# A change to a kernel

A Trainium2 kernel in Tile. Each change is traced through the code before it is run; then its result is given, and at the end why.

## The inputs

From the reference program:

~~~python
kernel_name = 'mk_adaln_d1_jaxref_r8_c929d4'
~~~

The reference program's inputs, by name, type and shape:

~~~text
L0_attn_x: float32 [16, 256, 128]
L0_attn_ln1_w: float32 [128]
L0_attn_Wq: float32 [128, 128]
L0_attn_Wk: float32 [128, 128]
L0_attn_Wv: float32 [128, 128]
L0_attn_rel_bias: float32 [32, 16]
L0_attn_scale: float32 [16]
L0_attn_Wo: float32 [128, 128]
L0_attn_ln2_w: float32 [128]
L0_attn_W1: float32 [128, 512]
L0_attn_W2: float32 [512, 128]
L0_ffn_gate_w: float32 [32, 128]
L0_ffn_w1: float32 [32, 128, 96]
L0_ffn_w3: float32 [32, 128, 96]
L0_ffn_w2: float32 [32, 96, 128]
L0_ffn_e_bias: float32 [32]
L0_c: float32 [16, 128]
L0_wmod: float32 [128, 768]
~~~

## The kernel

This version passes the check below. Lines that stand in the diff are not repeated here, as marked.

~~~python
from contextlib import ExitStack
import concourse.bass as bass
import concourse.tile as tile
from concourse import mybir
from concourse.masks import make_identity
from concourse._compat import with_exitstack
F32 = mybir.dt.float32
F32R = mybir.dt.float32r
AF = mybir.ActivationFunctionType
ALU = mybir.AluOpType
AX = mybir.AxisListType
P = 128
LN_EPS = 1e-5
RMS_EPS = 1e-6
KQ_EPS = 1e-6
# ... lines 16 to 21 stand in the diff
    los = list(range(exact))
    for b in range(exact, n_buckets):
        d = exact
        while d**exact < ratio ** (b - exact) * exact**exact:
            d += 1
        los.append(d)
    his = los[1:] + [longest]
    return [(lo, min(hi, longest)) for lo, hi in zip(los, his)]
@with_exitstack
def adaln_block(
    ctx: ExitStack,
    tc: tile.TileContext,
    x: bass.AP,
    ln1_w: bass.AP,
    Wq: bass.AP,
    Wk: bass.AP,
    Wv: bass.AP,
    rel_bias: bass.AP,
    scale: bass.AP,
    Wo: bass.AP,
    ln2_w: bass.AP,
    W1: bass.AP,
    W2: bass.AP,
    gate_w: bass.AP,
    w1: bass.AP,
    w3: bass.AP,
    w2: bass.AP,
    e_bias: bass.AP,
    c: bass.AP,
    wmod: bass.AP,
    out: bass.AP,
):
    nc = tc.nc
    B, S, E = x.shape
    H = scale.shape[0]
    D = E // H
    NB = rel_bias.shape[0]
    HID = W1.shape[1]
    NH = HID // P
    NE, _, I = w1.shape
    JE, IB = 4, 32
    NEG, NIB = NE // JE, I // IB
    BG = 2
    NG = B // BG
    TS = S // P
    NT = BG * TS
    T = BG * S
    HG = 4
    NHG = H // HG
    VW = 32
    GL = 3 * P - 1
    xf = x.rearrange("b s e -> (b s) e")
    of = out.rearrange("b s e -> (b s) e")
# ... lines 75 to 86 stand in the diff
    setup = ctx.enter_context(ExitStack())
    once = setup.enter_context(tc.tile_pool(name="once", bufs=1))
    def load_x(g):
        t = io.tile([P, NT, E], F32, tag="x", name="x_sb")
        nc.sync.dma_start(out=t, in_=xf[g * T : (g + 1) * T, :].rearrange("(i p) e -> p i e", p=P))
        return t
# ... lines 93 to 154 stand in the diff
    nc.vector.tensor_scalar(sc, sc, 0.5, None, ALU.mult)
    pt = misc()
    nc.tensor.transpose(pt[:, :B], sc, ident[:B, :B])
    scT = once.tile([P, B], F32, name="scT")
    nc.vector.tensor_copy(scT, pt[:, :B])
    def clamp_gain(dst, src, name):
        sign = once.tile(list(src.shape), F32, name=f"sign_{name}")
        nc.vector.tensor_scalar(sign, src, 0.0, 2.0, ALU.is_ge, ALU.mult)
        size = once.tile(list(src.shape), F32, name=f"size_{name}")
        nc.vector.tensor_scalar(size, src, -1.0, None, ALU.mult)
        nc.vector.tensor_tensor(size, size, src, ALU.max)
        nc.vector.tensor_scalar(size, size, 0.25, None, ALU.max)
        nc.vector.scalar_tensor_tensor(dst, sign, -1.0, size, ALU.add, ALU.mult)
    mod_a = once.tile([B, 3, E], F32, name="mod_a")
    pt = misc()
    nc.tensor.matmul(pt[:B, : 3 * E], scT, wmod_sb[:, : 3 * E], start=True, stop=True)
    nc.vector.tensor_copy(mod_a.rearrange("b k e -> b (k e)"), pt[:B, : 3 * E])
    nc.vector.tensor_scalar(mod_a[:, 1, :], mod_a[:, 1, :], 1.0, None, ALU.add)
    clamp_gain(mod_a[:, 2, :], mod_a[:, 2, :], "a")
    mod_d = dram.tile([NG, BG * 3 * E], F32, name="mod_d")
# ... lines 175 to 220 stand in the diff
        nc.gpsimd.tensor_tensor(r, r, minus_half, ALU.pow)
        return r
    def ln_stats(src, name):
        s6 = st.tile([P, NT, 6], F32, tag=f"s6_{name}", name=f"s6_{name}")
        mv = st.tile([P, NT, 2], F32, tag=f"mv_{name}", name=f"mv_{name}")
        for i in range(NT):
            nc.vector.bn_stats(s6[:, i, :], src[:, i, :])
            nc.vector.bn_aggr(mv[:, i, :], s6[:, i, :])
        return mv, rsqrt(mv[:, :, 1], LN_EPS, [P, NT], name)
    def mean_square_r(src, name):
        ss = st.tile([P, NT], F32, tag=f"ss_{name}", name=f"ss_{name}")
        for i in range(NT):
            sq = st.tile([P, E], F32, tag="sq_junk", name="sq_junk")
            nc.scalar.activation(sq, src[:, i, :], AF.Square, scale=E**-0.5, accum_out=ss[:, i : i + 1])
        return rsqrt(ss, RMS_EPS, [P, NT], name)
    def transposed(src):
        pt = misc()
# ... lines 238 to 255 stand in the diff
                h[:, i, :], x_sb[:, i, :], mv[:, i, 0:1], mod[:, b, 1, :], ALU.subtract, ALU.mult
            )
# ... lines 258 to 270 stand in the diff
                pt[:, : 3 * E], hT[:, i * P : (i + 1) * P], wqkv.rearrange("p n e -> p (n e)"), start=True, stop=True
            )
            nc.scalar.activation(
# ... lines 274 to 456 stand in the diff
        s = st.tile([P, NT, NE], F32, tag="s", name="s")
        sf = s.rearrange("p i e -> p (i e)")
# ... lines 459 to 468 stand in the diff
        nc.vector.memset(top[:, :, TOPK:], PAD)
# ... lines 470 to 476 stand in the diff
        tot = st.tile([P, NT], F32, tag="tot", name="tot")
        nc.vector.tensor_reduce(tot, sel_s, AX.X, ALU.add)
# ... lines 479 to 504 stand in the diff
        def product(w, eg, n, name):
            (wh, wl), (hh, hl) = w, h2
            p = ps_g.tile([P, T], F32, tag="pg", name=name)
            nc.tensor.matmul(p, wl[:, eg, n, :], hh, start=True, stop=False)
            nc.tensor.matmul(p, wh[:, eg, n, :], hl, start=False, stop=False)
            nc.tensor.matmul(p, wh[:, eg, n, :], hh, start=False, stop=True)
            return p
        def down():
            k, a = late.pop(0)
# ... lines 514 to 556 stand in the diff
        due[n] = next(streams[n], 1e9)
_INS = [
    "L0_attn_x", "L0_attn_ln1_w", "L0_attn_Wq", "L0_attn_Wk", "L0_attn_Wv", "L0_attn_rel_bias",
    "L0_attn_scale", "L0_attn_Wo", "L0_attn_ln2_w", "L0_attn_W1", "L0_attn_W2", "L0_ffn_gate_w",
    "L0_ffn_w1", "L0_ffn_w3", "L0_ffn_w2", "L0_ffn_e_bias", "L0_c", "L0_wmod",
]
_OUTS = [((16, 256, 128), "float32")]
def kernel(**inputs):
    import numpy as _np
    import concourse.bacc as _bacc
    import concourse.tile as _tile
    from concourse import mybir as _mybir
    from concourse.bass_utils import run_bass_kernel_spmd as _run
    nc = _bacc.Bacc("TRN2", target_bir_lowering=False, num_devices=1)
    arrays, args = {}, []
    for name in _INS:
        a = _np.ascontiguousarray(inputs[name])
        arrays[f"in_{name}_dram"] = a
        args.append(nc.dram_tensor(f"in_{name}_dram", a.shape, _mybir.dt.from_np(a.dtype), kind="ExternalInput").ap())
    for i, (shape, dtype) in enumerate(_OUTS):
        dt = _mybir.dt.from_np(_np.dtype(dtype))
        args.append(nc.dram_tensor(f"out_{i}_dram", shape, dt, kind="ExternalOutput").ap())
    with _tile.TileContext(nc) as tc:
        adaln_block(tc, *args)
    r = _run(nc, [arrays], core_ids=[0])
    got = tuple(r.results[0][f"out_{i}_dram"] for i in range(len(_OUTS)))
    return got[0]
~~~

## The check

Each version is built for the chip and then run in the instruction-level simulator with its race detector on. The run must end, and the outputs must be finite and agree with the reference within bounds. A version can fail by a data race, a semaphore race, a deadlock, NaN or inf, wrong values, a read of memory that it has not written, or a refusal by the build. The simulator fills memory that was never written with NaN and refuses most reads of bytes that still belong to an earlier tile. Tile gives a tile its slot at its first write; tiles of one tag take their slots in the order in which the code first writes them, while other ready work may be reordered; a deadlock over slots is found when the kernel is built.

## Change 1, to the kernel above

~~~diff
--- before.py
+++ after.py
@@ -16,6 +16,11 @@
 TOPK = 4
 PAD = -3.3e38
 TAKEN = -3.0e38
+PAR = dict(
+    misc=2, psc=2, pg=2, pe=6, sv=2, cb=4, a=6, late=3, nf=47.0, nb=19.0, ne=28.0, lag_b=1.0, lag_e=1.5,
+    lf=1.0, lb=0.5, le=1.0,
+    prep0=0.3, prep=0.03,
+)
 def bucket_ranges(n_buckets, max_distance, longest):
     exact = n_buckets // 2
     ratio = max_distance // exact
@@ -75,12 +80,14 @@
     const = ctx.enter_context(tc.tile_pool(name="const", bufs=1))
     dram = ctx.enter_context(tc.tile_pool(name="dram", bufs=1, space=bass.MemoryType.DRAM))
     dram2 = ctx.enter_context(tc.tile_pool(name="dram2", bufs=2, space=bass.MemoryType.DRAM))
-    io = ctx.enter_context(tc.tile_pool(name="io", bufs=3))
+    io = ctx.enter_context(tc.tile_pool(name="io", bufs=4))
     wk = ctx.enter_context(tc.tile_pool(name="wk", bufs=1))
     st = ctx.enter_context(tc.tile_pool(name="st", bufs=1))
-    ps_m = ctx.enter_context(tc.tile_pool(name="ps_m", bufs=2, space=bass.MemoryType.PSUM))
-    ps_s = ctx.enter_context(tc.tile_pool(name="ps_s", bufs=1, space=bass.MemoryType.PSUM))
-    ps_g = ctx.enter_context(tc.tile_pool(name="ps_g", bufs=3, space=bass.MemoryType.PSUM))
+    pp = ctx.enter_context(tc.tile_pool(name="pp", bufs=2))
+    ps_m = ctx.enter_context(tc.tile_pool(name="ps_m", bufs=PAR["misc"], space=bass.MemoryType.PSUM))
+    ps_s = ctx.enter_context(tc.tile_pool(name="ps_s", bufs=PAR["psc"], space=bass.MemoryType.PSUM))
+    ps_v = ctx.enter_context(tc.tile_pool(name="ps_v", bufs=1, space=bass.MemoryType.PSUM))
+    ps_g = ctx.enter_context(tc.tile_pool(name="ps_g", bufs=PAR["pg"], space=bass.MemoryType.PSUM))
     ps_o = ctx.enter_context(tc.tile_pool(name="ps_o", bufs=1, space=bass.MemoryType.PSUM))
     def misc():
         return ps_m.tile([P, 512], F32, tag="misc", name="misc")
@@ -93,62 +100,36 @@
     c_sb = once.tile([B, E], F32, name="c_sb")
     nc.sync.dma_start(out=c_sb, in_=c)
     wmod_sb = once.tile([P, 6 * E], F32, name="wmod_sb")
-    nc.sync.dma_start(out=wmod_sb, in_=wmod)
+    nc.sync.dma_start(out=wmod_sb[:, : 3 * E], in_=wmod[:, : 3 * E])
     xs = {0: load_x(0)}
+    ln1_col = const.tile([P, 1], F32, name="ln1_col")
+    nc.sync.dma_start(out=ln1_col, in_=ln1_w.rearrange("(e o) -> e o", o=1))
+    wqkv = const.tile([P, 3, E], F32, name="wqkv")
+    for n, w in enumerate((Wq, Wk, Wv)):
+        nc.sync.dma_start(out=wqkv[:, n, :], in_=w)
     rb_sb = once.tile([NB, H], F32, name="rb_sb")
     nc.sync.dma_start(out=rb_sb, in_=rel_bias)
     scale_col = once.tile([H, 1], F32, name="scale_col")
     nc.sync.dma_start(out=scale_col, in_=scale.rearrange("(h o) -> h o", o=1))
     scale_bc = const.tile([P, H], F32, name="scale_bc")
     nc.sync.dma_start(out=scale_bc, in_=scale.partition_broadcast(P))
-    ln1_col = const.tile([P, 1], F32, name="ln1_col")
-    nc.sync.dma_start(out=ln1_col, in_=ln1_w.rearrange("(e o) -> e o", o=1))
-    ln2_col = const.tile([P, 1], F32, name="ln2_col")
-    nc.sync.dma_start(out=ln2_col, in_=ln2_w.rearrange("(e o) -> e o", o=1))
-    wqkv = const.tile([P, 3, E], F32, name="wqkv")
-    for n, w in enumerate((Wq, Wk, Wv)):
-        nc.sync.dma_start(out=wqkv[:, n, :], in_=w)
-    wo_sb = const.tile([P, E], F32, name="wo_sb")
-    nc.sync.dma_start(out=wo_sb, in_=Wo)
-    w1a_sb = const.tile([P, HID], F32, name="w1a_sb")
-    nc.sync.dma_start(out=w1a_sb, in_=W1)
-    w2a_sb = const.tile([P, NH, E], F32, name="w2a_sb")
-    nc.sync.dma_start(out=w2a_sb, in_=W2.rearrange("(n p) e -> p n e", p=P))
-    gate_sb = once.tile([NE, E], F32, name="gate_sb")
-    nc.sync.dma_start(out=gate_sb, in_=gate_w)
-    ebias_bc = const.tile([P, NE], F32, name="ebias_bc")
-    nc.sync.dma_start(out=ebias_bc, in_=e_bias.partition_broadcast(P))
     ident = const.tile([P, P], F32, name="ident")
     make_identity(nc, ident)
+    staged = {}
+    SE = 8
+    def load_w13(k):
+        for name, w in (("w1", w1), ("w3", w3)):
+            staged[name, k] = once.tile([P, SE, I], F32, tag="staged", name=f"{name}_staged", bufs=6)
+            nc.gpsimd.dma_start(out=staged[name, k], in_=w[k : k + SE].rearrange("e h i -> h e i"))
+    for k in range(0, 3 * SE, SE):
+        load_w13(k)
     def filled(shape, value, name, pool=const):
         t = pool.tile(shape, F32, name=name)
         nc.vector.memset(t, value)
         return t
     eps_kq = filled([P, 1], KQ_EPS, "eps_kq")
+    ones_col = filled([P, 1], 1.0, "ones_col")
     minus_half = filled([P, NT], -0.5, "minus_half")
-    ones_col = filled([P, 1], 1.0, "ones_col")
-    va = filled([P, NT, H, VW], 0.0, "va")
-    nc.vector.memset(va[:, :, :, D : D + 1], 1.0)
-    qk4s = [filled([P, 2, H, 4, D], 0.0, f"qk4_{n}") for n in range(2)]
-    w13_sb = []
-    for w, name in ((w1, "w1"), (w3, "w3")):
-        staged = once.tile([P, NE, I], F32, name=f"{name}_staged")
-        nc.gpsimd.dma_start(out=staged, in_=w.rearrange("e h i -> h e i"))
-        hi = const.tile([P, NEG, NIB, P], F32R, name=f"{name}_hi")
-        lo = const.tile([P, NEG, NIB, P], F32R, name=f"{name}_lo")
-        for eg in range(NEG):
-            by_unit = staged[:, eg * JE : (eg + 1) * JE, :].rearrange("p j (n i) -> p j n i", i=IB)
-            h_out = hi[:, eg].rearrange("p n (j i) -> p j n i", i=IB)
-            l_out = lo[:, eg].rearrange("p n (j i) -> p j n i", i=IB)
-            nc.scalar.copy(h_out, by_unit)
-            nc.vector.tensor_tensor(l_out, by_unit, h_out.bitcast(F32), ALU.subtract)
-        w13_sb.append((hi, lo))
-    w1_sb, w3_sb = w13_sb
-    w2_sb = const.tile([P, NEG, NIB, E], F32, name="w2_sb")
-    w2v = w2.rearrange("(g j) (n i) h -> j n i g h", j=JE, i=IB)
-    for j in range(JE):
-        for n in range(NIB):
-            nc.gpsimd.dma_start(out=w2_sb[j * IB : (j + 1) * IB, :, n, :], in_=w2v[j, n])
     sc = once.tile([B, E], F32, name="sc")
     nc.scalar.activation(sc, c_sb, AF.Tanh, scale=0.5)
     nc.vector.scalar_tensor_tensor(sc, sc, 1.0, c_sb, ALU.add, ALU.mult)
@@ -175,46 +156,98 @@
     nc.sync.dma_start(
         out=mod_d.rearrange("g (b e) -> (g b) e", b=BG), in_=mod_a.rearrange("b k e -> b (k e)")
     )
-    mod_f = const.tile([P, 3, B], F32, name="mod_f")
-    pt = misc()
-    for k in range(3):
-        nc.tensor.matmul(
-            pt[:, k * B : (k + 1) * B], wmod_sb[:, (3 + k) * E : (4 + k) * E], scT, start=True, stop=True
+    mods = {}
+    def load_mod(g):
+        mods[g] = wk.tile([P, BG, 3, E], F32, tag="mod", name="mod", bufs=2)
+        nc.sync.dma_start(
+            out=mods[g].rearrange("p b k e -> p (b k e)"), in_=mod_d[g : g + 1, :].to_broadcast([P, BG * 3 * E])
         )
-    nc.vector.tensor_copy(mod_f.rearrange("p k b -> p (k b)"), pt[:, : 3 * B])
-    nc.vector.tensor_scalar(mod_f[:, 1, :], mod_f[:, 1, :], 1.0, None, ALU.add)
-    clamp_gain(mod_f[:, 2, :], mod_f[:, 2, :], "f")
-    nc.vector.tensor_scalar_mul(
-        wqkv.rearrange("p n e -> p (n e)"), wqkv.rearrange("p n e -> p (n e)"), ln1_col
-    )
-    nc.vector.tensor_scalar_mul(w1a_sb, w1a_sb, ln2_col)
-    gateT = const.tile([P, NE], F32, name="gateT")
-    pt = misc()
-    nc.tensor.transpose(pt[:, :NE], gate_sb, ident[:NE, :NE])
-    nc.vector.tensor_copy(gateT, pt[:, :NE])
+    load_mod(0)
     rbT = once.tile([H, NB], F32, name="rbT")
     pt = misc()
     nc.tensor.transpose(pt[:H, :NB], rb_sb, ident[:NB, :NB])
     nc.scalar.activation(rbT, pt[:H, :NB], AF.Exp, scale=scale_col)
     by_dist = once.tile([H, GL], F32, name="by_dist")
-    nc.vector.memset(by_dist[:, S - 1 :], 0.0)
+    nc.gpsimd.memset(by_dist[:, S - 1 :], 0.0)
     for b, (lo, hi) in enumerate(bucket_ranges(NB, 128, S)):
         lo = max(lo, 1)
         if hi > lo:
-            nc.vector.tensor_copy(by_dist[:, S - hi : S - lo], rbT[:, b : b + 1].to_broadcast([H, hi - lo]))
+            nc.gpsimd.tensor_copy(by_dist[:, S - hi : S - lo], rbT[:, b : b + 1].to_broadcast([H, hi - lo]))
     dist_d = dram.tile([H, GL], F32, name="dist_d")
     nc.sync.dma_start(out=dist_d, in_=by_dist)
     eb = const.tile([P, H, S], F32, name="eb")
     src = dist_d[:, :]
+    revs = []
     for n in range(TS):
-        rev = wk.tile([P, H, P], F32, tag="big", name="rev", bufs=2)
+        rev = wk.tile([P, H, P], F32, tag="qkT", name="rev", bufs=2)
         nc.sync.dma_start(
             out=rev, in_=bass.AP(src.tensor, src.offset + (TS - 1 - n) * P, [[1, P], [GL, H], [1, P]])
         )
-        nc.vector.tensor_copy(eb[:, :, n * P : (n + 1) * P], rev[:, :, ::-1])
-    setup.close()
-    pp = ctx.enter_context(tc.tile_pool(name="pp", bufs=2))
-    ex = ctx.enter_context(tc.tile_pool(name="ex", bufs=2))
+        revs.append(rev)
+    wo_sb = const.tile([P, E], F32, name="wo_sb")
+    nc.sync.dma_start(out=wo_sb, in_=Wo)
+    ln2_col = const.tile([P, 1], F32, name="ln2_col")
+    nc.sync.dma_start(out=ln2_col, in_=ln2_w.rearrange("(e o) -> e o", o=1))
+    w1a_sb = const.tile([P, HID], F32, name="w1a_sb")
+    nc.sync.dma_start(out=w1a_sb, in_=W1)
+    w2a_sb = const.tile([P, NH, E], F32, name="w2a_sb")
+    nc.sync.dma_start(out=w2a_sb, in_=W2.rearrange("(n p) e -> p n e", p=P))
+    nc.sync.dma_start(out=wmod_sb[:, 3 * E :], in_=wmod[:, 3 * E :])
+    gate_sb = once.tile([NE, E], F32, name="gate_sb")
+    nc.sync.dma_start(out=gate_sb, in_=gate_w)
+    ebias_bc = const.tile([P, NE], F32, name="ebias_bc")
+    nc.sync.dma_start(out=ebias_bc, in_=e_bias.partition_broadcast(P))
+    w2_sb = const.tile([P, NEG, NIB, E], F32, name="w2_sb")
+    w2v = w2.rearrange("(g j) (n i) h -> j n i g h", j=JE, i=IB)
+    for j in range(JE):
+        for n in range(NIB):
+            nc.gpsimd.dma_start(out=w2_sb[j * IB : (j + 1) * IB, :, n, :], in_=w2v[j, n])
+    nc.vector.tensor_scalar_mul(
+        wqkv.rearrange("p n e -> p (n e)"), wqkv.rearrange("p n e -> p (n e)"), ln1_col
+    )
+    va = const.tile([P, NT, H * (D + 1) + VW - D - 1], F32, name="va")
+    nc.gpsimd.memset(va, 1.0)
+    vh = va[:, :, : H * (D + 1)].rearrange("p i (h v) -> p i h v", v=D + 1)
+    qk4s = []
+    for n in range(2):
+        t = const.tile([P, 2, H, 4, D], F32, name=f"qk4_{n}")
+        nc.gpsimd.memset(t, 0.0)
+        qk4s.append(t)
+    mod_f = const.tile([P, 3, B], F32, name="mod_f")
+    gateT = const.tile([P, NE], F32, name="gateT")
+    w1_sb, w3_sb = (
+        [const.tile([P, NEG, NIB, P], F32R, name=f"{name}_{part}") for part in ("hi", "lo")] for name in ("w1", "w3")
+    )
+    def prepare():
+        for n in range(TS):
+            nc.vector.tensor_copy(eb[:, :, n * P : (n + 1) * P], revs[n][:, :, ::-1])
+            yield
+        pt = misc()
+        for k in range(3):
+            nc.tensor.matmul(
+                pt[:, k * B : (k + 1) * B], wmod_sb[:, (3 + k) * E : (4 + k) * E], scT, start=True, stop=True
+            )
+        nc.vector.tensor_copy(mod_f.rearrange("p k b -> p (k b)"), pt[:, : 3 * B])
+        nc.vector.tensor_scalar(mod_f[:, 1, :], mod_f[:, 1, :], 1.0, None, ALU.add)
+        clamp_gain(mod_f[:, 2, :], mod_f[:, 2, :], "f")
+        yield
+        nc.vector.tensor_scalar_mul(w1a_sb, w1a_sb, ln2_col)
+        pt = misc()
+        nc.tensor.transpose(pt[:, :NE], gate_sb, ident[:NE, :NE])
+        nc.vector.tensor_copy(gateT, pt[:, :NE])
+        yield
+        for eg in range(NEG):
+            for name, (hi, lo) in (("w1", w1_sb), ("w3", w3_sb)):
+                e0 = eg * JE % SE
+                by_unit = staged[name, eg * JE - e0][:, e0 : e0 + JE, :].rearrange("p j (n i) -> p j n i", i=IB)
+                h_out = hi[:, eg].rearrange("p n (j i) -> p j n i", i=IB)
+                l_out = lo[:, eg].rearrange("p n (j i) -> p j n i", i=IB)
+                nc.scalar.copy(h_out, by_unit)
+                nc.gpsimd.tensor_tensor(l_out, by_unit, h_out.bitcast(F32), ALU.subtract)
+                yield
+            if (eg + 1) * JE == SE:
+                load_w13(3 * SE)
+        setup.close()
     def rsqrt(src, eps, shape, name):
         r = st.tile(shape, F32, tag=f"r_{name}", name=f"r_{name}")
         nc.vector.tensor_scalar(r, src, eps, None, ALU.add)
@@ -238,18 +271,15 @@
         for i in range(NT):
             nc.tensor.transpose(pt[:, i * P : (i + 1) * P], src[:, i, :], ident)
         return pt
-    passed = {}
-    def attention(g):
+    fronts, passed = {}, {}
+    def front(g):
         x_sb = xs.pop(g)
+        mod = mods.pop(g)
         if g + 1 < NG:
             xs[g + 1] = load_x(g + 1)
-        mod = wk.tile([P, BG, 3, E], F32, tag="mod", name="mod", bufs=2)
-        nc.sync.dma_start(
-            out=mod.rearrange("p b k e -> p (b k e)"), in_=mod_d[g : g + 1, :].to_broadcast([P, BG * 3 * E])
-        )
         mv, rstd = ln_stats(x_sb, "ln1")
-        yield
-        h = wk.tile([P, NT, E], F32, tag="h", name="h")
+        yield 1
+        h = wk.tile([P, NT, E], F32, tag="h", name="h", bufs=2)
         for i in range(NT):
             b = i // TS
             nc.vector.scalar_tensor_tensor(
@@ -258,13 +288,14 @@
             nc.vector.scalar_tensor_tensor(
                 h[:, i, :], h[:, i, :], rstd[:, i : i + 1], mod[:, b, 0, :], ALU.mult, ALU.add
             )
-        yield
+        yield 1
         r1 = mean_square_r(h, "rms1")
         pt = transposed(h)
-        hT = wk.tile([P, T], F32, tag="half", name="hT", bufs=5)
+        hT = wk.tile([P, T], F32, tag="hT", name="hT")
         nc.vector.tensor_copy(hT, pt)
-        yield
+        yield 1
         qk = wk.tile([P, NT, 2 * H, D], F32, tag="qk", name="qk")
+        ss = st.tile([P, NT, 2 * H], F32, tag="ss_kq", name="ss_kq")
         for i in range(NT):
             pt = misc()
             nc.tensor.matmul(
@@ -274,183 +305,222 @@
                 qk[:, i].rearrange("p h d -> p (h d)"), pt[:, : 2 * E], AF.Copy, scale=r1[:, i : i + 1]
             )
             nc.vector.tensor_scalar_mul(
-                va[:, i, :, :D], pt[:, 2 * E : 3 * E].rearrange("p (h d) -> p h d", d=D), r1[:, i : i + 1]
-            )
-            if i % 2:
-                yield
+                vh[:, i, :, :D], pt[:, 2 * E : 3 * E].rearrange("p (h d) -> p h d", d=D), r1[:, i : i + 1]
+            )
+            sq = wk.tile([P, 2 * H, D], F32, tag="sq", name="sq", bufs=2)
+            nc.gpsimd.tensor_tensor(sq, qk[:, i], qk[:, i], ALU.mult)
+            yield 1
+            nc.vector.tensor_reduce(ss[:, i], sq, AX.X, ALU.add)
         qkf = qk.rearrange("p i h d -> p (i h) d")
-        sq = pp.tile([P, NT * 2 * H, D], F32, tag="p0", name="sq")
-        nc.gpsimd.tensor_tensor(sq, qkf, qkf, ALU.mult)
-        ss = st.tile([P, NT, 2 * H], F32, tag="ss_kq", name="ss_kq")
-        nc.vector.tensor_reduce(ss.rearrange("p i h -> p (i h)"), sq, AX.X, ALU.add)
-        yield
+        yield 1
         rkq = st.tile([P, NT, 2 * H], F32, tag="rkq", name="rkq")
         nc.scalar.activation(rkq, ss, AF.Sqrt, bias=eps_kq)
+        yield 1
         nc.vector.reciprocal(rkq, rkq)
         nc.vector.tensor_tensor(
             rkq[:, :, :H], rkq[:, :, :H], scale_bc[:, None, :].to_broadcast([P, NT, H]), ALU.mult
         )
-        yield
         nc.vector.tensor_tensor(
             qkf, qkf, rkq.rearrange("p i h -> p (i h)")[:, :, None].to_broadcast([P, NT * 2 * H, D]), ALU.mult
         )
-        yield
-        yn = wk.tile([P, NT, H, D], F32, tag="half", name="yn", bufs=5)
+        yield 1
+        qkTs = {}
+        def split(i):
+            qk4 = qk4s[i % 2]
+            src = qk[:, i].rearrange("p (n h) d -> p n h d", n=2)
+            nc.scalar.copy(qk4[:, 0, :, 0:2, :].bitcast(F32R), src[:, 0, :, None, :].to_broadcast([P, H, 2, D]))
+            nc.scalar.copy(qk4[:, 1, :, 0:3:2, :].bitcast(F32R), src[:, 1, :, None, :].to_broadcast([P, H, 2, D]))
+            for n, at in ((0, 2), (1, 1)):
+                nc.vector.tensor_tensor(
+                    qk4[:, n, :, at, :].bitcast(F32R), src[:, n], qk4[:, n, :, 0, :], ALU.subtract
+                )
+        def turn(i, n):
+            b = i // TS
+            if b not in qkTs:
+                qkTs[b] = wk.tile([P, 2, NHG, S], F32R, tag="qkT", name="qkT", bufs=2)
+            pt = misc()
+            for hg in range(NHG):
+                nc.tensor.transpose(
+                    pt[:, hg * P : (hg + 1) * P],
+                    qk4s[i % 2][:, n, hg * HG : (hg + 1) * HG].rearrange("p h c d -> p (h c d)"), ident,
+                )
+            nc.scalar.copy(
+                qkTs[b][:, n, :, (i % TS) * P : (i % TS + 1) * P], pt.rearrange("p (g t) -> p g t", t=P)
+            )
+        yn = wk.tile([P, NT, H, D], F32, tag="yn", name="yn")
+        ebv = eb.rearrange("p (g r) q -> p r g q", r=HG)
+        def weights(b, rg, kt, hgs):
+            nq = S - kt * P
+            rows = slice(rg * 4 * D, (rg + 1) * 4 * D)
+            ps = ps_s.tile([P, 512], F32, tag="psc", name="psc")
+            for a, hg in enumerate(hgs):
+                nc.tensor.matmul(
+                    ps[:, a * nq : (a + 1) * nq], qkTs[b][rows, 1, hg, kt * P : (kt + 1) * P],
+                    qkTs[b][rows, 0, hg, S - nq :], start=True, stop=True,
+                )
+            nc.scalar.activation(ps, ps, AF.Exp)
+            pe = pp.tile([P, len(hgs), nq], F32, tag="pe", name="pe", bufs=PAR["pe"])
+            nc.vector.tensor_tensor(
+                pe, ps.rearrange("p (a q) -> p a q", q=nq), ebv[:, rg, hgs[0] : hgs[-1] + 1, :nq], ALU.mult
+            )
+            return pe
+        def values(b, rg, pv, p0, p1):
+            for hg in range(NHG):
+                c0 = (hg * HG + rg) * (D + 1)
+                nc.tensor.matmul(
+                    pv[hg * VW : (hg + 1) * VW, rg % 2], va[:, b * TS, c0 : c0 + VW], p0[hg // 2][:, hg % 2, :],
+                    start=True, stop=False,
+                )
+            for hg in range(NHG):
+                c0 = (hg * HG + rg) * (D + 1)
+                nc.tensor.matmul(
+                    pv[hg * VW : (hg + 1) * VW, rg % 2, P:], va[:, b * TS + 1, c0 : c0 + VW], p1[:, hg, :],
+                    start=False, stop=True,
+                )
+        def divided(b, rg, sv):
+            pt = misc()
+            ptv = pt.rearrange("p (i n h v) -> p i n h v", i=TS, n=2, v=VW)
+            for i in range(TS):
+                for n in range(2):
+                    nc.tensor.transpose(
+                        pt[:, (2 * i + n) * P : (2 * i + n + 1) * P], sv[:, n, i * P : (i + 1) * P], ident
+                    )
+            rs = st.tile([P, TS, 2, NHG], F32, tag="rs", name="rs")
+            nc.vector.tensor_scalar(rs, ptv[:, :, :, :, D], 1e-36, None, ALU.max)
+            nc.vector.reciprocal(rs, rs)
+            for i in range(TS):
+                heads = yn[:, b * TS + i].rearrange("p (g r) d -> p r g d", r=HG)
+                nc.vector.tensor_tensor(
+                    heads[:, rg - 1 : rg + 1], ptv[:, i, :, :, :D],
+                    rs[:, i, :, :, None].to_broadcast([P, 2, NHG, D]), ALU.mult,
+                )
+        for i in range(TS):
+            split(i)
+            yield 1
+            turn(i, 0)
+            yield 0.5
+            turn(i, 1)
+            yield 0.5
+        ahead = [(split, (i,)) if n < 0 else (turn, (i, n)) for i in range(TS, NT) for n in (-1, 0, 1)]
+        todo = []
         for b in range(BG):
-            t0 = b * TS
-            qkT = wk.tile([P, 2, NHG, S], F32R, tag="big", name="qkT", bufs=2)
-            for i in range(TS):
-                qk4 = qk4s[i % 2]
-                src = qk[:, t0 + i].rearrange("p (n h) d -> p n h d", n=2)
-                nc.scalar.copy(qk4[:, 0, :, 0:2, :].bitcast(F32R), src[:, 0, :, None, :].to_broadcast([P, H, 2, D]))
-                nc.scalar.copy(qk4[:, 1, :, 0:3:2, :].bitcast(F32R), src[:, 1, :, None, :].to_broadcast([P, H, 2, D]))
-                for n, at in ((0, 2), (1, 1)):
-                    nc.vector.tensor_tensor(
-                        qk4[:, n, :, at, :].bitcast(F32R), src[:, n], qk4[:, n, :, 0, :], ALU.subtract
-                    )
-                yield 0.5
+            for rg in range(HG):
+                p0 = []
                 for n in range(2):
-                    pt = misc()
-                    for hg in range(NHG):
-                        nc.tensor.transpose(
-                            pt[:, hg * P : (hg + 1) * P],
-                            qk4[:, n, hg * HG : (hg + 1) * HG].rearrange("p h c d -> p (h c d)"), ident,
-                        )
-                    nc.scalar.copy(
-                        qkT[:, n, :, i * P : (i + 1) * P], pt.rearrange("p (g t) -> p g t", t=P)
-                    )
-                yield 0.5
-            for gp in range(NHG):
-                hgs = (2 * (gp // 2), 2 * (gp // 2) + 1)
-                rgs = (2 * (gp % 2), 2 * (gp % 2) + 1)
-                ebv = eb.rearrange("p (g r) q -> p r g q", r=HG)
-                def weights(kt, nq):
-                    ps = ps_s.tile([P, 2, 512], F32, tag="psc", name="psc")
-                    psc = ps[:, :, : 2 * nq].rearrange("p r (g q) -> p r g q", g=2)
-                    for a, hg in enumerate(hgs):
-                        for r, rg in enumerate(rgs):
-                            rows = slice(rg * 32, (rg + 1) * 32)
-                            nc.tensor.matmul(
-                                psc[:, r, a], qkT[rows, 1, hg, kt * P : (kt + 1) * P], qkT[rows, 0, hg, S - nq :],
-                                start=True, stop=True,
-                            )
-                    nc.scalar.activation(psc, psc, AF.Exp)
-                    pe = pp.tile([P, 2, 2, nq], F32, tag=f"p{kt}", name="pe")
-                    nc.vector.tensor_tensor(
-                        pe, psc, ebv[:, rgs[0] : rgs[1] + 1, hgs[0] : hgs[1] + 1, :nq], ALU.mult
-                    )
-                    return pe
-                p0 = weights(0, S)
-                yield 0.5
-                p1 = weights(1, S - P)
-                yield 0.5
-                if gp % 2 == 0:
-                    pv = misc().rearrange("p (n q) -> p n q", n=2)
-                for a, hg in enumerate(hgs):
-                    for r, rg in enumerate(rgs):
-                        at = pv[(2 * a + r) * VW : (2 * a + r + 1) * VW, gp % 2]
-                        nc.tensor.matmul(at, va[:, t0, hg * HG + rg, :], p0[:, r, a, :], start=True, stop=False)
-                for a, hg in enumerate(hgs):
-                    for r, rg in enumerate(rgs):
-                        at = pv[(2 * a + r) * VW : (2 * a + r + 1) * VW, gp % 2, P:]
-                        nc.tensor.matmul(at, va[:, t0 + 1, hg * HG + rg, :], p1[:, r, a, :], start=False, stop=True)
-                if gp % 2 == 0:
-                    continue
-                yield 0.5
-                sv = pp.tile([P, 2, S], F32, tag="sv", name="sv")
-                nc.scalar.copy(sv.rearrange("p a q -> p (a q)"), pv.rearrange("p a q -> p (a q)"))
-                yield 0.5
-                pt = misc()
-                ptv = pt.rearrange("p (i n h v) -> p i n h v", i=TS, n=2, v=VW)
-                for i in range(TS):
-                    for n in range(2):
-                        nc.tensor.transpose(
-                            pt[:, (2 * i + n) * P : (2 * i + n + 1) * P], sv[:, n, i * P : (i + 1) * P], ident
-                        )
-                rs = st.tile([P, TS, 2, HG], F32, tag="rs", name="rs")
-                nc.vector.tensor_scalar(rs, ptv[:, :, :, :, D], 1e-36, None, ALU.max)
-                nc.vector.reciprocal(rs, rs)
-                for i in range(TS):
-                    for n in range(2):
-                        heads = yn[:, t0 + i].rearrange("p (a n r) d -> p a n r d", n=2, r=2)
-                        nc.vector.tensor_tensor(
-                            heads[:, hgs[0] : hgs[1] + 1, n], ptv[:, i, n, :, :D].rearrange("p (a r) d -> p a r d", r=2),
-                            rs[:, i, n, :].rearrange("p (a r) -> p a r", r=2)[:, :, :, None].to_broadcast([P, 2, 2, D]),
-                            ALU.mult,
-                        )
-                yield 0.5
+                    p0.append(weights(b, rg, 0, (2 * n, 2 * n + 1)))
+                    yield 0.7
+                    if ahead:
+                        f, a = ahead.pop(0)
+                        f(*a)
+                        yield 0.7
+                    if todo:
+                        f, a = todo.pop(0)
+                        f(*a)
+                        yield 0.7
+                p1 = weights(b, rg, 1, range(NHG))
+                yield 0.7
+                if todo:
+                    f, a = todo.pop(0)
+                    f(*a)
+                    yield 0.7
+                if rg % 2 == 0:
+                    pv = ps_v.tile([P, 2, S], F32, tag="pv", name="pv")
+                todo.append((values, (b, rg, pv, p0, p1)))
+                if rg % 2:
+                    def saved(b, rg, pv):
+                        sv = pp.tile([P, 2, S], F32, tag="sv", name="sv", bufs=PAR["sv"])
+                        nc.scalar.copy(sv, pv)
+                        todo.append((divided, (b, rg, sv)))
+                    todo.append((saved, (b, rg, pv)))
+        while todo:
+            f, a = todo.pop(0)
+            f(*a)
+            yield 0.7
         pt = misc()
         for b in range(BG):
             for kt in range(TS):
                 nc.tensor.matmul(
-                    pt[:1, b * E : (b + 1) * E], ones_col, va[:, b * TS + kt, :, :D], start=(kt == 0), stop=(kt == TS - 1)
+                    pt[:1, b * E : (b + 1) * E], ones_col, vh[:, b * TS + kt, :, :D], start=(kt == 0), stop=(kt == TS - 1)
                 )
         for b in range(BG):
             nc.vector.tensor_scalar_mul(
                 yn[:1, b * TS].rearrange("p h d -> p (h d)"), pt[:1, b * E : (b + 1) * E], 1.0 / S
             )
-        yield
+        fronts[g] = x_sb, mod, h, yn
+        yield 1
+    def temp(name, shape=None):
+        return wk.tile(shape or [P, NT, E], F32, tag="half", name=name, bufs=3)
+    def back(g):
+        x_sb, mod, h, yn = fronts.pop(g)
         pt = transposed(yn.rearrange("p i h d -> p i (h d)"))
-        yT = wk.tile([P, T], F32, tag="half", name="yT", bufs=5)
+        yT = temp("yT", [P, T])
         nc.scalar.copy(yT, pt)
-        yield
+        yield 1
         pt = misc()
         for i in range(NT):
             nc.tensor.matmul(pt[:, i * E : (i + 1) * E], yT[:, i * P : (i + 1) * P], wo_sb, start=True, stop=True)
-        y = wk.tile([P, NT, E], F32, tag="half", name="y", bufs=5)
+        y = temp("y")
         nc.vector.tensor_tensor(
             y.rearrange("p i e -> p (i e)"), pt, h.rearrange("p i e -> p (i e)"), ALU.add
         )
-        yield
+        yield 1
         pt = transposed(y)
-        zT = wk.tile([P, T], F32, tag="half", name="zT", bufs=5)
+        zT = temp("zT", [P, T])
         nc.scalar.copy(zT, pt)
         r2 = mean_square_r(y, "rms2")
-        yield
-        a1 = wk.tile([P, NH, T], F32, tag="big", name="a1", bufs=2)
-        for n in range(NH):
+        yield 1
+        x2 = temp("x2")
+        for b in range(BG):
+            a1 = wk.tile([P, NH, S], F32, tag="a1", name="a1", bufs=2)
+            for n in range(0, NH, 2):
+                pt = misc()
+                for k in range(2):
+                    nc.tensor.matmul(
+                        pt[:, k * S : (k + 1) * S], w1a_sb[:, (n + k) * P : (n + k + 1) * P], zT[:, b * S : (b + 1) * S],
+                        start=True, stop=True,
+                    )
+                nc.scalar.activation(a1[:, n : n + 2, :].rearrange("p n t -> p (n t)"), pt, AF.Relu)
+                yield 1
             pt = misc()
-            nc.tensor.matmul(pt, w1a_sb[:, n * P : (n + 1) * P], zT, start=True, stop=True)
-            nc.scalar.activation(a1[:, n, :], pt, AF.Relu)
-            yield
-        pt = misc()
-        for i in range(NT):
-            for n in range(NH):
-                nc.tensor.matmul(
-                    pt[:, i * E : (i + 1) * E], a1[:, n, i * P : (i + 1) * P], w2a_sb[:, n, :],
-                    start=(n == 0), stop=(n == NH - 1),
-                )
-        x2 = wk.tile([P, NT, E], F32, tag="half", name="x2", bufs=5)
-        for i in range(NT):
-            nc.vector.scalar_tensor_tensor(
-                x2[:, i, :], pt[:, i * E : (i + 1) * E], r2[:, i : i + 1], y[:, i, :], ALU.mult, ALU.add
-            )
-        yield
-        for b in range(BG):
+            for i in range(TS):
+                for n in range(NH):
+                    nc.tensor.matmul(
+                        pt[:, i * E : (i + 1) * E], a1[:, n, i * P : (i + 1) * P], w2a_sb[:, n, :],
+                        start=(n == 0), stop=(n == NH - 1),
+                    )
             part = x2[:, b * TS : (b + 1) * TS, :]
+            for i in range(TS):
+                t = b * TS + i
+                nc.vector.scalar_tensor_tensor(
+                    x2[:, t, :], pt[:, i * E : (i + 1) * E], r2[:, t : t + 1], y[:, t, :], ALU.mult, ALU.add
+                )
             nc.vector.tensor_tensor(part, part, mod[:, b, 2:3, :].to_broadcast([P, TS, E]), ALU.mult)
+            yield 1
+        if g + 2 < NG:
+            load_mod(g + 2)
         nc.vector.tensor_tensor(x_sb, x2, x_sb, ALU.add)
         x2 = x_sb
         mv, rstd = ln_stats(x2, "ln2")
-        yield
-        xh = wk.tile([P, NT, E], F32, tag="half", name="xh", bufs=5)
+        yield 1
+        xh = temp("xh")
         for i in range(NT):
             nc.vector.tensor_scalar(
                 xh[:, i, :], x2[:, i, :], mv[:, i, 0:1], rstd[:, i : i + 1], ALU.subtract, ALU.mult
             )
+        yield 0.5
         pt = transposed(xh)
-        h2T = wk.tile([P, T], F32, tag="half", name="h2T", bufs=5)
+        h2T = temp("h2T", [P, T])
         for b in range(BG):
             n = g * BG + b
             nc.scalar.activation(
                 h2T[:, b * S : (b + 1) * S], pt[:, b * S : (b + 1) * S], AF.Identity,
                 bias=mod_f[:, 0, n : n + 1], scale=mod_f[:, 1, n : n + 1],
             )
-        h2h = ex.tile([P, T], F32R, tag="h2h", name="h2h", bufs=2)
+        h2h = wk.tile([P, T], F32R, tag="h2h", name="h2h", bufs=2)
         nc.scalar.copy(h2h, h2T)
-        h2l = ex.tile([P, T], F32R, tag="h2l", name="h2l", bufs=2)
+        h2l = wk.tile([P, T], F32R, tag="h2l", name="h2l", bufs=2)
         nc.vector.tensor_tensor(h2l, h2T, h2h.bitcast(F32), ALU.subtract)
-        yield
+        yield 1
         pt = misc()
         for i in range(NT):
             nc.tensor.matmul(pt[:, i * NE : (i + 1) * NE], h2T[:, i * P : (i + 1) * P], gateT, start=True, stop=True)
@@ -459,10 +529,10 @@
         nc.scalar.activation(sf, pt[:, : NT * NE], AF.Exp, scale=-1.0)
         nc.vector.tensor_scalar(sf, sf, 1.0, None, ALU.add)
         nc.vector.reciprocal(sf, sf)
-        yield
         v = st.tile([P, NT, NE + 4], F32, tag="v", name="v")
         nc.gpsimd.memset(v[:, :, NE:], PAD)
         nc.vector.tensor_tensor(v[:, :, :NE], s, ebias_bc[:, None, :].to_broadcast([P, NT, NE]), ALU.add)
+        yield 1
         top = st.tile([P, NT, 8], F32, tag="top", name="top")
         for i in range(NT):
             nc.vector.max(top[:, i, :], v[:, i, :])
@@ -470,7 +540,7 @@
         vr = st.tile([P, NT, NE + 4], F32, tag="vr", name="vr")
         for i in range(NT):
             nc.vector.match_replace(vr[:, i, :], top[:, i, :], v[:, i, :], TAKEN)
-        yield
+        yield 1
         sel_s = st.tile([P, NT, NE], F32, tag="sel_s", name="sel_s")
         nc.vector.tensor_tensor(sel_s, v[:, :, :NE], vr[:, :, :NE], ALU.not_equal)
         nc.vector.tensor_tensor(sel_s, sel_s, s, ALU.mult)
@@ -479,26 +549,33 @@
         nc.vector.reciprocal(tot, tot)
         nc.vector.tensor_scalar(tot, tot, 0.5, None, ALU.mult)
         nc.vector.tensor_tensor(sel_s, sel_s, tot[:, :, None].to_broadcast([P, NT, NE]), ALU.mult)
-        yield
+        yield 1
         pt = misc()
         for i in range(NT):
             nc.tensor.transpose(pt[:NE, i * P : (i + 1) * P], sel_s[:, i, :], ident)
-        cT = wk.tile([NE, T], F32, tag="half", name="cT", bufs=5)
+        cT = temp("cT", [NE, T])
         nc.scalar.copy(cT, pt[:NE, :])
         cd = dram2.tile([NE, T], F32, tag="cd", name="cd")
         nc.sync.dma_start(out=cd, in_=cT)
+        passed[g] = x2, (h2h, h2l), cd
+        yield 1
+    ex = []
+    def experts(g):
+        x2, h2, cd = passed.pop(g)
+        if not ex:
+            ex.append(ctx.enter_context(tc.tile_pool(name="ex", bufs=2)))
         cbs = []
-        for eg in range(NEG):
-            cb = ex.tile([P, T], F32, tag="cb", name="cb", bufs=10)
-            for j in range(JE):
-                nc.sync.dma_start(
-                    out=cb[j * IB : (j + 1) * IB, :], in_=cd[eg * JE + j : eg * JE + j + 1, :].to_broadcast([IB, T])
-                )
-            cbs.append(cb)
-        passed[g] = x2, (h2h, h2l), cbs
-        yield
-    def experts(g):
-        x2, h2, cbs = passed.pop(g)
+        def load_cb():
+            if len(cbs) < NEG:
+                eg = len(cbs)
+                cb = ex[0].tile([P, T], F32, tag="cb", name="cb", bufs=PAR["cb"])
+                for j in range(JE):
+                    nc.sync.dma_start(
+                        out=cb[j * IB : (j + 1) * IB, :], in_=cd[eg * JE + j : eg * JE + j + 1, :].to_broadcast([IB, T])
+                    )
+                cbs.append(cb)
+        for _ in range(PAR["cb"] - 1):
+            load_cb()
         po = ps_o.tile([P, T], F32, tag="po", name="po")
         chunks = [(eg, n) for eg in range(NEG) for n in range(NIB)]
         late = []
@@ -514,43 +591,63 @@
             eg, n = chunks[k]
             nc.tensor.matmul(po, w2_sb[:, eg, n, :], a, start=(k == 0), stop=(k == len(chunks) - 1))
         for k, (eg, n) in enumerate(chunks):
+            if n == 0 and k:
+                load_cb()
             pg = product(w1_sb, eg, n, "pg")
-            pu = product(w3_sb, eg, n, "pu")
-            a = ex.tile([P, T], F32, tag="a", name="a", bufs=5)
+            a = ex[0].tile([P, T], F32, tag="a", name="a", bufs=PAR["a"])
             nc.scalar.activation(a, pg, AF.Tanh, scale=0.5)
             nc.vector.scalar_tensor_tensor(a, a, 1.0, pg, ALU.add, ALU.mult)
+            yield 0.5
+            pu = product(w3_sb, eg, n, "pu")
             nc.vector.tensor_tensor(a, a, pu, ALU.mult)
             nc.gpsimd.tensor_tensor(a, a, cbs[eg], ALU.mult)
             late.append((k, a))
-            if len(late) > 2:
+            if len(late) > PAR["late"]:
                 down()
-            yield
+            yield 0.5
         while late:
             down()
-        oT = wk.tile([P, T], F32, tag="half", name="oT", bufs=5)
+            yield 0.5
+        oT = ex[0].tile([P, T], F32, tag="a", name="oT", bufs=PAR["a"])
         for b in range(BG):
             nc.vector.tensor_scalar_mul(
                 oT[:, b * S : (b + 1) * S], po[:, b * S : (b + 1) * S], mod_f[:, 2, g * BG + b : g * BG + b + 1]
             )
-        yield
+        yield 0.5
         pt = transposed(oT.rearrange("p (i t) -> p i t", t=P))
         nc.vector.tensor_tensor(
             x2.rearrange("p i e -> p (i e)"), pt, x2.rearrange("p i e -> p (i e)"), ALU.add
         )
         nc.sync.dma_start(out=of[g * T : (g + 1) * T, :].rearrange("(i p) e -> p i e", p=P), in_=x2)
-        yield
-    STEPS_A, STEPS_F, LAG = 37.0, 27.0, 1.15
-    def stream(part, steps, lag):
+        yield 1
+    def stream(part, needs, lag, length, steps):
         for g in range(NG):
             done = 0.0
+            late = 0.0
+            while needs is not None and g not in needs:
+                yield g + lag + late
+                late += 0.01
             gen = part(g)
             while True:
-                yield g + lag + min(done / steps, 0.999)
+                yield g + lag + max(late, length * done / steps)
                 step = next(gen, 0)
                 if step == 0:
                     break
-                done += step or 1.0
-    streams = [stream(attention, STEPS_A, 0.0), stream(experts, STEPS_F, LAG)]
+                done += step
+    def once_prepared():
+        gen = prepare()
+        k = 0
+        while True:
+            yield PAR["prep0"] + PAR["prep"] * k
+            if next(gen, gen) is gen:
+                break
+            k += 1
+    load_mod(1)
+    streams = [
+        once_prepared(), stream(front, None, 0.0, PAR["lf"], PAR["nf"]),
+        stream(back, fronts, PAR["lag_b"], PAR["lb"], PAR["nb"]),
+        stream(experts, passed, PAR["lag_e"], PAR["le"], PAR["ne"]),
+    ]
     due = [next(s) for s in streams]
     while min(due) < 1e9:
         n = due.index(min(due))
~~~

### Trace

1. The diff, in order.
 - `PAR`: pool depths and stream timings, such as `nf=47.0`, `lf=1.0`, `prep0=0.3`, `prep=0.03`.
 - Pools: `io` 4, `pp` opened early, PSUM `ps_m`/`ps_s`/`ps_v`/`ps_g`/`ps_o`.
 - Setup loads: reordered; `wmod` in two halves; `staged` in tag `staged`, bufs 6.
 - `load_mod`, `by_dist` on gpsimd, and `rev` now in tag `qkT`, bufs 2.
 - `va` packed at D+1 columns per head, memset to 1.0.
 - `prepare()`: a generator that now holds the `eb` copies, `mod_f`, `gateT` and the w1/w3 splits.
 - `attention` becomes `front` and `back`, with `weights`, `values`, `saved`, `divided`.
 - `experts`: lazy `ex` pool and `load_cb`.
 - `stream`: new due times; four streams merged by `min(due)`.

2. PSUM: do the pools fit? misc 2, psc 2 at 512 fp32, pv 1 at 2×256 fp32, pg 2, po 1. That makes 8 banks of 2 KiB, exactly the eight that the Trainium skill's PSUM page gives. It fits.

3. `va`: are the 32-wide slices inside the row? `pv[hg * VW : ...]` fills 128 partitions with NHG=4, so H=16 and D=8. The width is 16·9+32−9=167. The first c0 is 0, a middle one (hg=1, rg=2) is 54, the last is 15·9=135, and 135+32=167. Column D of each head keeps 1.0 from the memset, because `vh[:, i, :, :D]` writes only 8 of 9. The remaining lanes are neighbours' values, which `divided` drops through `:D` and `D`. In bounds.

4. Does accumulation in `pv` lose a partial sum? For each hg, `start=True` clears the bits of bank × quadrant hg, and the later `start=False` onto `P:` finds bits set by that same p0 matmul. The other rg half of the bank is complete by then, and the PSUM page says that only bits are cleared, not data. Sums survive.

5. Row tiles in psc: one `weights` call uses one `rows` slice (32 partitions of one rg) for all its matmuls, and the next call takes the other psc bank. Two row tiles do not share a bank at once. Closed.

6. Who writes `eb` before the first `weights` reads it? The only writer is in `prepare()`: `nc.vector.tensor_copy(eb[:, :, n * P : (n + 1) * P], revs[n][:, :, ::-1])`. `once_prepared` yields first at `PAR["prep0"]` = 0.30 and runs nothing before that due time is the minimum.

7. `front(0)` by hand; due is done/47.
 - done 0: stats. done 1: h. done 2: hT. Each yields 1.
 - done 3, 4, 5, 6: the four qk trips, one `yield 1` each, giving 7.
 - done 7: the last reduce and `qkf`. done 8: Sqrt. done 9: reciprocal and scaling. This gives 10.
 - done 10: split(0). 11: turn(0,0). 11.5: turn(0,1). 12: split(1). 13: turn(1,0). 13.5: turn(1,1). This gives 14.
 - done 14: `weights(0, 0, 0, (0, 1))`, at due 14/47 = 0.2979.
 Since 0.2979 < 0.30, this call is traced before the first step of `prepare()`. The `back` stream is at 1.0 and `experts` at 1.5, so neither interferes.

8. The read in that call is `ebv[:, rg, hgs[0] : hgs[-1] + 1, :nq]` with nq=256, both halves of `eb`. No traced instruction has written `eb` under any name. The next step is `prepare` at 0.30, copying half 0. Then comes `front` at 14.7/47=0.3128 with `split(2)`, then at 15.4/47=0.3277 the second `weights`, still ahead of half 1 at 0.33. So the multiplications precede the copies in traced order, and the later copies become write-after-read dependents of them.

9. Can the scheduler hoist the `eb` copy above that read? Tile tracks RAW, WAR and WAW from the order in which the code accesses a tile, so the copy waits for the read. Reordering applies only to ready work, and the copy is not ready.

10. Slots of tag `qkT`: `rev` 0 and `rev` 1 are first written by their DMAs during setup and hold both slots (bufs=2, 8 KiB each). The first write of `qkTs[0]` is in turn(0,0), at 11/47=0.234, and needs a `rev` slot released. Had the `eb` copy been independent, it could simply run earlier and free the slot. Step 9 removes that way out.

11. The chain in full:
 - the first write of `qkTs[0]` (`nc.scalar.copy(qkTs[b]...)`) waits for `rev` 0's release;
 - that release waits for its last accessor, the `eb` copy with n=0;
 - the copy waits, by WAR, for the `pe` multiplication that reads `eb`;
 - that multiplication needs `ps` after Exp, which needs the matmul on `qkTs[b][rows, 1, ...]`;
 - the matmul needs `qkTs[0]` to be written.
 This is a cycle. The other slot does not help: `rev` 1 is released after the n=1 copy, which waits on the same multiplication because it reads columns up to 256.

12. Remaining places. `prepare` has 2+1+1+16=20 steps, ending near 0.9, before `experts` opens `ex` at 1.5, so `setup.close()` comes first. `load_w13(3 * SE)` refills `staged` only after the readers of block 0 are traced. `mod` has two slots, with `load_mod(g + 2)` after the last use of `mod` g. No further finding.

13. Weighing: two faults come from one ordering. `eb` is read before any write, which would show as unwritten memory in a run. Before a run, the slot cycle of step 11 already stops the schedule, on any ordering the scheduler may choose, and such a deadlock is found at build. The forecast is a deadlock over the `qkT` slots, with the unwritten read of `eb` as the second possibility if it is noticed first.

Verdict before the run: it deadlocks (chance of passing: 4 in 100).

### Result

The version deadlocked.

~~~text
DeadlockException: Deadlock detected!
Tile x_sb_2506 (needed by I-2507, InstDMACopy from kernel.py::98) is waiting for a slot of tag 'x' of pool 'io' (bufs=4); all of that tag's slots are held by x_sb_1542, x_sb_242, x_sb_726, x_sb_96.
Tile mod_892 (needed by I-893, InstDMACopy from kernel.py::162) is waiting for a slot of tag 'mod' (without tag= or offset=, a tile's tag is its name) of pool 'wk' (bufs=2); all of that tag's slots are held by mod_155, mod_240.
Tile mv_ln1_2509 (needed by I-2511, InstBNStatsAggregate from kernel.py::261) is waiting for a slot of tag 'mv_ln1' (without tag= or offset=, a tile's tag is its name) of pool 'st' (bufs=1); all of that tag's slots are held by mv_ln1_1545.
Tile v_1895 (needed by I-1896, InstMemset from kernel.py::533) is waiting for a slot of tag 'v' (without tag= or offset=, a tile's tag is its name) of pool 'st' (bufs=1); all of that tag's slots are held by v_962.
Tile qkT_325 (needed by I-331, InstTensorCopy from kernel.py::347) is waiting for a slot of tag 'qkT' (without tag= or offset=, a tile's tag is its name) of pool 'wk' (bufs=2); all of that tag's slots are held by rev_197, rev_199.
Tile misc_342 (needed by I-343, InstMatmult from kernel.py::343) is waiting for a slot of tag 'misc' (without tag= or offset=, a tile's tag is its name) of pool 'ps_m' (bufs=2); all of that tag's slots are held by misc_326, misc_332.
If the tiles on a line above must be live at the same time, raise bufs= for their tag or give some of them another tag.
  line 676, in kernel: with _tile.TileContext(nc) as tc:
~~~

## Trying a fix

Steps 7 to 11 found this. The message's qkT_325, held off by rev_197 and rev_199, is their cycle; the x, mod, v, mv_ln1 and misc lines are tiles queued behind it. `prep0=0.3` lies past 14/47=0.2979, so both `eb` copies must be traced earlier.

~~~diff
--- before.py
+++ after.py
@@ -20,5 +20,5 @@
     misc=2, psc=2, pg=2, pe=6, sv=2, cb=4, a=6, late=3, nf=47.0, nb=19.0, ne=28.0, lag_b=1.0, lag_e=1.5,
     lf=1.0, lb=0.5, le=1.0,
-    prep0=0.3, prep=0.03,
+    prep0=0.2, prep=0.03,
 )
 def bucket_ranges(n_buckets, max_distance, longest):
~~~

The `eb` copies now fall due at 0.20 and 0.23, before `turn(0, 0)` at 0.234 and the first `weights` at 0.2979. They depend only on the `rev` loads, so both `qkT` slots come free and `eb` is written before it is read. `prepare` still ends before `back` at 1.0 and `experts` at 1.5, and no `misc` tile lives across a yield. What remains is a fault in the new attention code that the deadlock hid. Chance of passing: 88 in 100.

The patched version passed the check.

The run confirms that `prep0=0.2` is enough for the check; the patched version was not run on a chip. The `x`, `mod`, `v`, `mv_ln1` and `misc` waits went with it while every `bufs` stayed as it was, which bears out that they were "queued behind it". The patch cures the fault and keeps the interleaving, giving up only the later start of `prepare()`. The order still rests on due times, so a larger `nf`, which makes the first `weights` due earlier, or a larger `prep0` could bring the fault back.

## Why change 1 failed

The deciding rule is Tile's dependency tracking in traced order, together with slot release after a tile's last accessor. A writer traced after a reader of the same bytes of a tile must wait for that reader, and it keeps every slot of which it is the last reader.

Before the change, setup copied each `rev` into `eb` before any attention code was traced, so both the data and the slots were ready in time.

On a chip. The build stops while the instructions are being ordered, so no program exists and nothing reaches a chip.

The trace in hindsight. Right outcome, by the real cause. Steps 6 to 11 decide it, and they hold but for one sentence of step 8, which says too much: "the multiplications precede the copies" holds for both copies only of the first multiplication, since the second `weights`, at 0.3277, is traced after the copy of half 0 at 0.30. The first one alone closes the cycle, so the forecast stands. Step 3 calls the remaining lanes "neighbours' values", but for the last head they are the 1.0 padding of `va`; `divided` drops them all the same. The message confirms the `qkT` slots held by the two `rev` tiles. It does not name the write-after-read link of step 9, which rests on Tile's tracking; the passing run, in which only the due times of `prepare()` moved, bears it out. Step 13's second fault, reading `eb` unwritten, springs from the same order. The patched version does not have it, since both copies precede the read; in the failing version that read was not run.

To carry over. When setup work becomes a generator interleaved by due times, compute the due time of each consumer's first read against that of the writer. Then check whether the late writer also holds slots that the consumer needs.
